# A change to a kernel

A Trainium2 kernel in raw Bass. Each change is traced through the code before it is run; then its result is given, and at the end why.

## The inputs

From the reference program:

~~~python
kernel_name = 'mk_early_fusion_embed_d1_tok_img256_r4_931b13'
~~~

The reference program's inputs, by name, type and shape:

~~~text
x: float32 [64, 1, 84, 84]
x_txt: int32 [64, 128]
L0_tok_weight: float32 [1600, 64]
L0_tok_bias: float32 [64]
L0_txt_leaf_ids: int32 [2048, 8]
L0_txt_op_ids: int32 [2048, 7]
L0_txt_comp_emb: float32 [256, 64]
L0_txt_op_emb: float32 [64, 64]
L0_txt_W_bin: float32 [192, 64]
L0_txt_b_bin: float32 [64]
L0_txt_gamma: float32 [64]
L0_txt_beta: float32 [64]
L0_attn_w_qkv: float32 [192, 64]
L0_attn_b_qkv: float32 [192]
L0_attn_w_proj: float32 [64, 64]
L0_attn_b_proj: float32 [64]
L0_attn_scale: float32 []
L0_attn_riem_scale: float32 []
L0_attn_grassman_scale: float32 []
L0_attn_bn_gamma: float32 [24]
L0_attn_bn_beta: float32 [24]
L0_attn_bn_mean: float32 [24]
L0_attn_bn_var: float32 [24]
L0_attn_conv_w: float32 [8, 24]
L0_attn_conv_b: float32 [8]
L0_ffn_Wr: float32 [64, 8]
L0_ffn_W1s: float32 [64, 256]
L0_ffn_b1s: float32 [256]
L0_ffn_W2s: float32 [256, 64]
L0_ffn_b2s: float32 [64]
L0_ffn_W1p: float32 [8, 64, 256]
L0_ffn_b1p: float32 [8, 256]
L0_ffn_W2p: float32 [8, 256, 64]
L0_ffn_b2p: float32 [8, 64]
~~~

## The kernel

This version passes the check below. Parts that the changes do not touch are left out, as marked.

~~~python
from contextlib import ExitStack
import concourse.bass as bass
from concourse import mybir
F32 = mybir.dt.float32
BF16 = mybir.dt.bfloat16
I32 = mybir.dt.int32
ACT = mybir.ActivationFunctionType
ALU = mybir.AluOpType
AX = mybir.AxisListType
P = 128
D = 64
B = 64
PAIRS = B // 2
TXT, TOK = 128, 5
N = TXT + TOK
# ... lines 16 to 20 left out
GROUPS = [range(j, min(j + 3, TILES)) for j in range(0, TILES, 3)]
NG = len(GROUPS)
PH, PW, SW, PX = 64, 25, 12, 84
STRUCTS, LEAVES, INNER = 2048, 8, 7
OPS, VOCAB = 64, 256
ST = STRUCTS // P
TS = ST // 2
LEAFC, OPC = LEAVES * P, INNER * P
EXPERTS, FF = 8, 256
# ... lines 30 to 35 stand in the diff
    eng.wait_ge(sem, value)
def within(t, lo, hi):
    return not isinstance(t, int) or lo <= t < hi
def slots(eng, first, lo, hi, last, step, body):
    for t in range(first, lo):
        body(t, t % step)
    assert (hi - lo) % step == 0
    with eng.Fori(0, (hi - lo) // step) as i:
        for u in range(step):
            body(step * i + (lo + u), (lo + u) % step)
    for t in range(hi, last):
        body(t, t % step)
# ... lines 48 to 50 left out
    def step(self, ins):
        ins.then_inc(self.sem, 1)
        self.count += 1
        self.eng.wait_ge(self.sem, self.count)
def build(nc, a, out):
    ctx = ExitStack()
    with ctx:
        ctx.enter_context(nc.allow_non_contiguous_dma(reason="strided loads of weights and indices"))
        def sb(name, shape, dt=F32):
            return ctx.enter_context(nc.sbuf_tensor(name, shape, dt))
        def sem(name):
            return ctx.enter_context(nc.semaphore(name))
        bank = [ctx.enter_context(nc.psum_tensor(f"bank{i}", [P, 512], F32)) for i in range(8)]
        root_dram = nc.dram_tensor("root_table", [STRUCTS, D], F32, kind="Internal").ap()
        ident = sb("ident", [P, P])
        ident2 = sb("ident2", [P, D])
        group_of = sb("group_of", [P, G])
        head_of = sb("head_of", [P, H])
        lane_of = sb("lane_of", [P, 8])
        group_ones = sb("group_ones", [P, P])
        ones_row = sb("ones_row", [1, P])
        ones_col = sb("ones_col", [P, 1])
# ... lines 73 to 76 left out
        h_txt = sb("h_txt", [P, B, D])
        h_tok = sb("h_tok", [2 * TOK, PAIRS, D])
        hn_t = sb("hn_t", [P, PAIRS, N])
# ... lines 80 to 85 left out
        wp_pair = sb("wp_pair", [P, P])
        wp_both = sb("wp_both", [P, D])
        wr_both = sb("wr_both", [P, EXPERTS])
        wr_pair = sb("wr_pair", [P, 2, EXPERTS])
        b_qkv = sb("b_qkv", [P, 3])
# ... lines 91 to 100 stand in the diff
        bn_inv = sb("bn_inv", [3 * H, 4])
        conv_a = sb("conv_a", [3 * H, H])
        pick_sq = sb("pick_sq", [3 * H, P])
        pick_lin = sb("pick_lin", [3 * H, D])
# ... lines 105 to 111 left out
        router = sb("router", [P, B, EXPERTS])
        router_tok = sb("router_tok", [2 * TOK, PAIRS, EXPERTS])
# ... lines 114 to 116 left out
        def carver():
            at = [0]
            def carve(shape, dt=F32, parts=P):
                n = 1
                for s in shape:
                    n *= s
                words = n if dt != BF16 else (n + 1) // 2
                v = arena[0:parts, at[0]:at[0] + words]
                at[0] += words
                assert at[0] <= ARENA, at[0]
                if dt != F32:
                    v = v.bitcast(dt)
                names = "abcde"[:len(shape)]
                if len(shape) > 1:
                    v = v.rearrange(f"p ({' '.join(names)}) -> p {' '.join(names)}",
                                    **dict(zip(names, shape)))
                return v
            carve.used = at
            return carve
        one = carver()
# ... lines 137 to 168 left out
        one.at_txt = one.used[0]
# ... lines 170 to 180 left out
        hn_txt = one([B, D])
        hn_tok = one([PAIRS, D], F32, 2 * TOK)
        ln_sq = xs.rearrange("p a b -> p (a b)")[:, 0:B * D].rearrange("p (a b) -> p a b", a=B)
        st_txt = [one([2, D]) for _ in range(2)]
        st_tok = [one([2, D], F32, 2 * TOK) for _ in range(2)]
        hs = [one([NP]) for _ in range(2)]
# ... lines 187 to 192 stand in the diff
        ym = qr([H, 3 * HD, HD])
        yt = qr([H * 3 * HD * (HD - 1)])
        qsd = qr([H])
# ... lines 196 to 232 left out
        hs2 = [two([N]) for _ in range(2)]
        tk10 = [two([2, TOK]) for _ in range(2)]
        three = carver()
        rt_m = three([B])
        rt_w = three([B, EXPERTS])
# ... lines 238 to 246 stand in the diff
            if name not in E:
                E[name] = sem(name)
            return E[name]
# ... lines 250 to 252 left out
        def ln_slice(g):
# ... lines 254 to 258 left out
            parts, n = r.stop, c.stop - c.start
# ... lines 260 to 263 left out
        def weights(dve, ch):
# ... lines 265 to 271 left out
            for b in range(2):
                half, cols = slice(b * D, b * D + D), slice(b * D, b * D + D)
# ... lines 274 to 277 left out
                nc.vector.tensor_copy(wv_pair[half, cols], turned[2][half])
                nc.vector.tensor_copy(wp_pair[half, cols], turned[3][half])
                nc.vector.tensor_copy(wqk_top[:, b, :], turned[b])
                nc.vector.tensor_copy(wr_pair[half, b, :], wr_both[half, :])
            nc.vector.tensor_copy(wp_both[:, :], turned[3])
            nc.vector.tensor_copy(conv_x[:, :].rearrange("c (b o k) -> c b o k", b=2, o=H),
# ... lines 284 to 289 stand in the diff
            nc.vector.tensor_scalar(conv_a[:, :], conv_t[:, :], bn_inv[:, 2:3], score_scale[:, :], ALU.mult, ALU.mult)
            ch.step(nc.vector.tensor_tensor(bn_inv[:, 3:4], bn[:, 2:3], bn_inv[:, 2:3], ALU.mult))
            nc.vector.tensor_tensor(bn_inv[:, 3:4], bn[:, 1:2], bn_inv[:, 3:4], ALU.subtract).then_inc(ev("conv_ready"), 1)
            dve.wait_ge(ev("conv_mm"), 1)
            nc.vector.tensor_copy(lin_a[:, :], bank[6][0:D, 8:16])
            ch.step(nc.vector.tensor_copy(score_c[:, 0:1], bank[6][:, 16:17]))
# ... lines 296 to 298 left out
            nc.vector.scalar_tensor_tensor(score_c[:, 1:2], lane_of[:, 7:8], MASKED, score_c[:, 0:1], ALU.mult,
                                           ALU.add).then_inc(ev("weights_ready"), 1)
        def factorise(dve):
            cs = ev("qr_chain")
            n = [0]
            def step(ins):
                ins.then_inc(cs, 1)
                n[0] += 1
                dve.wait_ge(cs, n[0])
# ... lines 308 to 313 left out
            last = nc.vector.tensor_tensor(
                ym[:, :, HD:2 * HD, :], bank[1][:, :].rearrange("p (t h c) -> p h t c", t=QB, h=H),
                b_top[:, :].rearrange("p (h c) -> p h c", h=H).unsqueeze(2).to_broadcast([P, H, QB, HD]), ALU.add)
            for c in range(QB):
# ... lines 318 to 330 left out
                last = nc.vector.tensor_tensor(ym[:, :, :, c + 1:], ym[:, :, :, c + 1:], tmp, ALU.subtract)
# ... lines 332 to 352 left out
            for q in range(2):
                v = bank[2 + q][:, :].rearrange("p (i x b t) -> p b t x i", i=4, x=2, b=2)
                for b in range(2):
                    half = slice(b * D, b * D + D)
                    nc.vector.tensor_copy(bases[half, :, :, 4 * q:4 * q + 4], v[half, b]).then_inc(ev("bases_ready"), 1)
        def attention_dve(dve, s, u):
            p1 = 1 - u
            a, b1, b2 = within(s, 0, PAIRS), within(s - 1, 0, PAIRS), within(s - 2, 0, PAIRS)
            prep = within(s + 1, 0, PAIRS)
            def scores(j):
# ... lines 363 to 367 left out
                parts = [[i for i in GROUPS[j] if i < masked], [i for i in GROUPS[j] if i >= masked]]
# ... lines 369 to 436 left out
            if b2:
# ... lines 438 to 442 left out
                for b in range(2):
                    half, src = slice(b * D, b * D + D), slice(TXT + b * TOK, TXT + b * TOK + TOK)
# ... lines 445 to 448 left out
            if b2:
# ... lines 450 to 452 left out
                nc.vector.tensor_copy(router_tok[:, bass.ds(t, 1), :],
                                      bank[7][0:2 * TOK, 2 * EXPERTS:3 * EXPERTS].unsqueeze(1)).then_inc(ev("router_out"), 1)
            scores(4)
            if b1:
                dve.wait_ge(ev("exp_done"), s)
                need(dve, ev("av_done"), s - 1)
                nc.vector.tensor_reduce(es, ll[p1].rearrange("p t n -> p n t"), AX.X, ALU.add).then_inc(ev("es_ready"), 1)
            scores(5)
            if b1:
# ... lines 462 to 466 left out
                for b in range(2):
                    half = slice(b * D, b * D + D)
                    ins = nc.vector.tensor_tensor(ot5[half, b, :], bank[4][half, TXT:N], rec[half, TXT:N], ALU.mult)
                ins.then_inc(ev("ot_ready"), 1)
        def route(dve):
            dve.wait_ge(ev("hn2_ready"), PAIRS)
            dve.wait_ge(ev("router_out"), PAIRS)
            ch = Chain(dve, ev("route_chain"))
            for i, (r, x) in enumerate(ROUTES()):
                parts, n = r.shape[0], r.shape[1]
# ... lines 477 to 479 left out
                nc.vector.tensor_tensor(x, r, m.unsqueeze(2).to_broadcast(full), ALU.subtract).then_inc(ev("rt_shifted"), 1)
# ... lines 481 to 487 left out
                other, own = x.unsqueeze(2).to_broadcast(square), x.unsqueeze(3).to_broadcast(square)
                nc.vector.tensor_tensor(gt, other, own, ALU.is_gt)
                ch.step(nc.vector.tensor_tensor(eq, other, own, ALU.is_equal))
                ch.step(nc.vector.tensor_tensor(eq, eq, earlier[0:parts].unsqueeze(1).to_broadcast(square), ALU.mult))
                ch.step(nc.vector.tensor_tensor(gt, gt, eq, ALU.add))
                ch.step(nc.vector.tensor_reduce(rank, gt, AX.X, ALU.add))
# ... lines 494 to 519 stand in the diff
            tl = ev("tree_loaded")
            loads = [
                (ids_raw[:, 0:LEAFC], a["leaf_ids"].rearrange("(t s) l -> t (s l)", t=ST)),
                (ids_raw[:, LEAFC:], a["op_ids"].rearrange("(t s) l -> t (s l)", t=ST)),
# ... lines 524 to 532 left out
            for dst, src in loads:
                sp.dma_start(dst, src).then_inc(tl, 16)
            kl = ev("tok_loaded")
            x = a["x"].rearrange("b c h w -> (b c) h w")
            sp.dma_start(xs[0:PH], x[:, 0:PH, :].rearrange("b h w -> h b w")).then_inc(kl, 16)
            sp.dma_start(xs[PH:P, :, 0:PX - 1], x[:, 0:PH, 1:PX].rearrange("b h w -> h b w")).then_inc(kl, 16)
            w = a["tok_weight"].rearrange("(h w) d -> h w d", h=PH)
            sp.dma_start(wt[0:PH], w[:, 0:PW:2, :]).then_inc(kl, 16)
            sp.dma_start(wt[PH:P, 0:PW // 2, :], w[:, 1:PW:2, :]).then_inc(kl, 16)
            for b in range(2):
                sp.dma_start(btok[b * D:b * D + D], a["tok_bias"].rearrange("(d o) -> d o", o=1)).then_inc(kl, 16)
            wl = ev("weights_loaded")
            n = [0]
            def load(dst, src):
                sp.dma_start(dst, src).then_inc(wl, 16)
                n[0] += 1
            for b in range(2):
                load(wn[:, 0:3, b, :], a["w_qkv"].rearrange("(s c) d -> c s d", s=3))
                load(wn[:, 3, b, :], a["w_proj"])
                half = slice(b * D, b * D + D)
                for s in range(3):
                    load(b_qkv[half, s:s + 1], a["b_qkv"][s * D:s * D + D].rearrange("(d o) -> d o", o=1))
# ... lines 555 to 570 stand in the diff
            for i, name in enumerate(["scale", "riem_scale", "grassman_scale"]):
                load(score_scale[i * H:i * H + H, :], a[name].partition_broadcast(H))
            load(cb_row[:, :], a["conv_b"].rearrange("(o c) -> o c", o=1))
            assert n[0] == WLOADS, n[0]
            def store_roots(s, _):
                if within(s - 2, 0, TS):
                    need(sp, ev("roots_ready"), s - 1)
                    sp.dma_start(root_dram.rearrange("(i u s) d -> i s u d", u=2, s=P)[s - 2], lv_g[2]).then_inc(
                        ev("roots_stored"), 16)
            slots(sp, 0, 2, TS, TS + 2, 1, store_roots)
            def diag(s, u):
                t, par = s + 1, 1 - u
                if within(t, 0, PAIRS):
                    sp.wait_ge(ev("k_copied"), t + 1)
                    if isinstance(t, int) and t < 2:
                        sp.wait_ge(ev("blocks_zero"), 2)
                    for g in range(G):
                        r = slice(8 * g, 8 * g + 8)
                        sp.dma_start(kbd[par][r, :, g, :], kk[par][r, :, :]).then_inc(ev("k_diag"), 16)
                    if isinstance(t, int) and t == 0:
                        sp.wait_ge(ev("v_copied"), 1)
                    else:
                        sp.wait_ge(ev("vt_done"), NVT * t)
                    for g in range(G):
                        r = slice(8 * g, 8 * g + 8)
                        sp.dma_start(vbt[r, g, :], vv[par][r, :]).then_inc(ev("v_diag"), 16)
# ... lines 597 to 603 stand in the diff
                sp.dma_start(pairs_out[t, 1, 0:TOK, :], yo[2][TOK:2 * TOK, :]).then_inc(ev("out_stored"), 16)
            slots(sp, 0, 2, PAIRS, PAIRS, 2, store)
            sp.wait_ge(ev("out_stored"), 64 * PAIRS)
        @block.gpsimd
        def _(pool):
            ch = Chain(pool, ev("pool_chain"))
# ... lines 610 to 623 left out
            diagonal(ident[:, :], [[-1, P]]).then_inc(ev("ident_ready"), 1)
# ... lines 625 to 630 left out
            pool.wait_ge(ev("earlier_ones"), 1)
            nc.gpsimd.affine_select(out=earlier[:, :, :], in_=earlier[:, :, :], compare_op=ALU.is_gt, fill=0.0,
                                    base=0, pattern=[[1, EXPERTS], [-1, EXPERTS]], channel_multiplier=0)
            for z in (wk_dup, wqk_pair, wr_pair):
# ... lines 635 to 643 stand in the diff
                pool.wait_ge(ev(f"normed{level}"), s + 1)
                if level < 2:
                    need(pool, ev(f"kids{level}"), s)
                else:
                    need(pool, ev("roots_stored"), 16 * s)
                nc.gpsimd.tensor_tensor(lv_g[level], lv_h[level], gamma_bc.unsqueeze(1).to_broadcast(shape),
                                        ALU.mult).then_inc(ev(f"gained{level}"), 1)
                pool.wait_ge(ev(f"gained{level}"), s + 1)
                nc.gpsimd.tensor_tensor(lv_g[level], lv_g[level], beta_bc.unsqueeze(1).to_broadcast(shape),
                                        ALU.add).then_inc(ev(f"leveled{level}" if level < 2 else "roots_raw" if first else "roots_ready"), 1)
# ... lines 654 to 666 left out
            for b in range(B):
                nc.gpsimd.indirect_dma_start(
                    out=h_txt[:, b, :], out_offset=None, in_=root_dram,
                    in_offset=bass.IndirectOffsetOnAxis(ap=txt_idx[:, b:b + 1], axis=0)).then_inc(
# ... lines 671 to 677 left out
            def attention(s, u):
                t, par = s + 1, 1 - u
                if within(t, 0, PAIRS):
# ... lines 681 to 686 left out
                    nc.gpsimd.tensor_tensor(mkx[par], bases[:, bass.ds(t, 1), 1, :].to_broadcast([P, H, HD]),
                                            head_of[:, :].unsqueeze(2).to_broadcast([P, H, HD]),
                                            ALU.mult).then_inc(ev("mq_ready"), 1)
# ... lines 690 to 701 left out
        def _(act):
# ... lines 703 to 750 left out
            nc.scalar.activation(tok_t.rearrange("p a b -> p (a b)"), bank[0][:, 0:PAIRS * TOK], ACT.Gelu,
                                 bias=btok).then_inc(ev("tok_gelu"), 1)
# ... lines 753 to 761 left out
            def first(s, u):
# ... lines 763 to 769 left out
                if within(s - 1, 0, PAIRS):
                    act.wait_ge(ev("hs_ready"), s)
                    nc.scalar.activation(hn_t[:, bass.ds(s - 1, 1), :], hs[1 - u][:, 0:N].unsqueeze(1),
                                         ACT.Identity).then_inc(ev("hn_t_ready"), 1)
# ... lines 774 to 777 left out
            def attention(s, u):
                t1, p1 = s + 1, 1 - u
# ... lines 780 to 784 left out
                def turned(r):
# ... lines 786 to 788 left out
                    nc.scalar.activation(vbd[u][:, VTS[r].start:VTS[r].stop, :],
                                         bank[5][:, 0:n * P].rearrange("p (a b) -> p a b", a=n),
                                         ACT.Identity).then_inc(ev("vt_copied"), 1)
                for j in range(NG):
# ... lines 793 to 795 left out
                    if within(t1, 0, PAIRS):
                        if j == 0:
                            act.wait_ge(ev("q_mm"), t1 + 1)
                            need(act, ev("lg_done"), NG * (t1 - 1))
                            nc.scalar.activation(qq[p1].rearrange("p a b -> p (a b)"), bank[6][:, 0:2 * N], ACT.Identity,
                                                 bias=b_qkv[:, 0:1]).then_inc(ev("q_copied"), 1)
                        if j == 1:
                            act.wait_ge(ev("v_mm"), t1 + 1)
                            need(act, ev("v_diag"), 16 * G * (t1 - 1))
                            nc.scalar.activation(vv[p1][:, 0:N], bank[6][:, 0:N], ACT.Identity,
                                                 bias=b_qkv[:, 2:3]).then_inc(ev("v_copied"), 1)
                            act.wait_ge(ev("p_mm"), t1 + 1)
                            need(act, ev("q2_mm"), t1 - 1)
                            nc.scalar.activation(pm[p1][D:P].rearrange("p a b -> p (a b)"), bank[5][D:P, 0:P],
                                                 ACT.Identity).then_inc(ev("p_copied"), 1)
                        if j == 2:
                            act.wait_ge(ev("q2_mm"), t1 + 1)
                            nc.scalar.activation(qq[p1][D:P].rearrange("p a b -> p (a b)"), bank[6][D:P, 0:2 * N],
                                                 ACT.Identity).then_inc(ev("q2_ready"), 1)
# ... lines 815 to 817 left out
                    if j == 4 and within(s - 1, 0, PAIRS):
                        act.wait_ge(ev("sub_done"), s)
                        nc.scalar.activation(ll[p1], ll[p1], ACT.Exp).then_inc(ev("exp_done"), 1)
                    if j == 4 and within(s, 0, PAIRS):
                        turned(2)
                        turned(3)
                    if j == 5 and within(s, 0, PAIRS):
# ... lines 825 to 847 stand in the diff
            dve.wait_ge(ev("tree_loaded"), 160)
            dve.wait_ge(ev("ident_ready"), 1)
            nc.vector.tensor_copy(ids_all[:, 0:LEAFC].rearrange("t (l s) -> t l s", l=LEAVES),
# ... lines 851 to 865 left out
            nc.vector.tensor_tensor(comp, comp, comp_st[:, 0, :].unsqueeze(2).to_broadcast([P, 2, D]),
                                    ALU.subtract).then_inc(ev("comp_centred"), 1)
            dve.wait_ge(ev("comp_sq"), 1)
            nc.vector.tensor_reduce(comp_st[:, 1, :], comp_sq, AX.X, ALU.add).then_inc(ev("comp_var"), 1)
# ... lines 870 to 896 left out
            def pick_ids(s, u):
                if not isinstance(s, int) or 2 * s + u > 0:
                    dve.wait_ge(ev("ids_bc"), 2 * s + u)
                nc.vector.tensor_scalar(ids_one, ids_all, ident[0:ST, bass.ds(2 * s + u, 1)], None,
                                        ALU.mult).then_inc(ev("ids_picked"), 1)
# ... lines 902 to 952 left out
            for g in range(5):
# ... lines 954 to 964 left out
                nc.vector.tensor_tensor(w["hn"], w["hn"], w["r"].unsqueeze(2).to_broadcast(w["shape"]),
                                        ALU.mult).then_inc(ev("hn_ready"), 1)
# ... lines 967 to 969 left out
            def first(s, u):
                p1 = 1 - u
# ... lines 972 to 980 left out
                if within(s - 1, 0, PAIRS):
# ... lines 982 to 985 left out
                    nc.vector.tensor_tensor(qkt[p1], bank[4 + p1][0:TOK, 0:2 * P].rearrange("p (a b) -> p a b", a=2),
                                            b_qk_rows[0:TOK, :].unsqueeze(1).to_broadcast([TOK, 2, P]),
                                            ALU.add).then_inc(ev("qk_ready"), 1)
                if within(s - 2, 0, PAIRS):
                    dve.wait_ge(ev("gram_mm"), s - 1)
                    shape = [P, 2, G, HD]
                    nc.vector.tensor_tensor(gm[u], bank[6 + u][:, 0:2 * P].rearrange("p (a g b) -> p a g b", a=2, g=G),
                                            group_of[:, :].unsqueeze(1).unsqueeze(3).to_broadcast(shape),
                                            ALU.mult).then_inc(ev("gm_ready"), 1)
                    dve.wait_ge(ev("gm_ready"), s - 1)
                    for x in range(2):
                        half = slice(x * D, x * D + D)
# ... lines 998 to 1003 left out
            for x in range(2):
                for b in range(2):
                    half = slice(b * D, b * D + D)
# ... lines 1007 to 1016 left out
                nc.vector.memset(qq[par], 0.0)
                nc.vector.memset(pm[par], 0.0)
            nc.vector.memset(vbt, 0.0).then_inc(ev("blocks_zero"), 1)
# ... lines 1020 to 1026 stand in the diff
            pe.wait_ge(ev("ident_ready"), 1)
            pe.wait_ge(ev("comp_ready"), 1)
            for v in range(2):
                pe.transpose(bank[0][:, v * P:v * P + P], comp_d[:, v, :, :].rearrange("p c d -> p (c d)"), ident[:, :])
            pe.transpose(bank[0][0:D, 256:256 + OPS], op_raw, ident[0:OPS, 0:OPS]).then_inc(ev("comp_turned"), 1)
            pe.wait_ge(ev("comp_copied"), 1)
            for side in range(2):
                half = slice(side * D, side * D + D)
# ... lines 1035 to 1037 left out
            mm(bank[2][0:OPS, 0:D], ones_row[:, 0:OPS], bc_row, start=False, stop=True).then_inc(ev("tables"), 1)
# ... lines 1039 to 1063 left out
            def turn(level, s, dst):
# ... lines 1065 to 1067 left out
                else:
                    pe.wait_ge(ev("kids0_copied"), min(s + 2, TS) if isinstance(s, int) else s + 2)
# ... lines 1070 to 1106 left out
            for b in range(2):
                for c in range(steps):
                    last = c == steps - 1
                    rows = slice(0, PH if last else P)
# ... lines 1111 to 1129 left out
            def first(s, u):
                p1 = 1 - u
# ... lines 1132 to 1168 left out
            def attention(s, u):
                t1, p1 = s + 1, 1 - u
# ... lines 1171 to 1183 left out
                def mixed(j):
# ... lines 1185 to 1188 left out
                    for i, tile in enumerate(GROUPS[j]):
                        cols = slice(i * N, i * N + N)
# ... lines 1191 to 1208 left out
                for j in range(NG):
# ... lines 1210 to 1234 left out
                    if j == 1 and b1:
# ... lines 1236 to 1238 left out
                        pe.transpose(bank[7][0:TOK, P:2 * P], mxv[:, TXT:N], ident[:, :]).then_inc(ev("t1_done"), 1)
                    if j == 2 and b1:
                        pe.wait_ge(ev("mn_ready"), s)
                        pe.transpose(bank[7][:, 0:TXT], mnx.rearrange("p a b -> p (a b)"), ident[:, :])
                        pe.transpose(bank[7][:, TXT:N], mnx5.rearrange("p a b -> p (a b)"),
                                     ident[0:TOK, 0:TOK]).then_inc(ev("t2_done"), 1)
                    if j == 2 and prep:
                        pe.wait_ge(ev("p_copied"), t1 + 1)
                        pe.wait_ge(ev("v_copied"), t1 + 1)
# ... lines 1248 to 1251 left out
                    if j == 3 and b2:
                        pe.wait_ge(ev("hn2_rows"), s - 1)
                        pe.wait_ge(ev("sub_done"), min(s, PAIRS) if isinstance(s, int) else s)
                        pe.transpose(bank[7][:, 0:TXT], hn2.rearrange("p a b -> p (a b)"), ident[:, :])
                        pe.transpose(bank[7][:, TXT:TXT + 2 * TOK], hn2k.rearrange("p a b -> p (a b)"),
                                     ident[0:2 * TOK, 0:2 * TOK]).then_inc(ev("t4a_done"), 1)
# ... lines 1258 to 1273 left out
                if b1:
# ... lines 1275 to 1283 left out
                    mm(bank[7][:, 0:P], ot[:, 0:TXT], wp_pair[:, :], start=True, stop=False)
                    mm(bank[7][:, 0:P], ones_row[:, :], bp_row[:, :, :].rearrange("p a b -> p (a b)"), start=False, stop=True)
                    mm(bank[7][0:2 * TOK, P:P + D], ot5.rearrange("p a b -> p (a b)"), wp_both[:, :], start=True, stop=False)
                    mm(bank[7][0:2 * TOK, P:P + D], ones_row[:, 0:2 * TOK], bp_row[:, 0, :], start=False,
                       stop=True).then_inc(ev("pr_done"), 1)
# ... lines 1289 to 1331 stand in the diff
_OUTS = [((B, N, D), "float32")]
_PREFIXES = ("L0_tok_", "L0_txt_", "L0_attn_", "L0_ffn_")
def _short(name):
    for p in _PREFIXES[1:]:
# ... lines 1336 to 1356 left out
~~~

## The check

Each version is built for the chip and then run in the instruction-level simulator with its race detector on. The run must end, and the outputs must be finite and agree with the reference within bounds. A version can fail by a data race, a semaphore race, a deadlock, NaN or inf, wrong values, a read of memory that it has not written, or a refusal by the build. The simulator fills memory that was never written with NaN and refuses most reads of bytes that still belong to an earlier tile.

## Change 1, to the kernel above

~~~diff
--- before.py
+++ after.py
@@ -30,6 +30,7 @@
 CH = (EXPERTS + 1) * FF // P
 EPS = 1e-5
 MASKED = -1.0e30
+HG = 4
 def need(eng, sem, value):
     if isinstance(value, int) and value <= 0:
         return
@@ -91,10 +92,13 @@
         b_qk_rows = sb("b_qk_rows", [P, P])
         b_top = sb("b_top", [P, D])
         bp_row = sb("bp_row", [1, 2, D])
-        w1_pad = sb("w1_pad", [P, 2, EXPERTS + 1, FF])
+        w1_split = sb("w1_split", [P, 3, EXPERTS + 1, FF], BF16)
         w2_s = sb("w2_s", [P, EXPERTS + 1, 2, D])
         b1_col = sb("b1_col", [P, EXPERTS + 1, 2])
-        b2_row = sb("b2_row", [1, EXPERTS + 1, D])
+        b2_rows = sb("b2_rows", [D, D])
+        b2_split = sb("b2_split", [D, 3, D], BF16)
+        b2s_col = sb("b2s_col", [P, 1])
+        sel_e = sb("sel_e", [D, EXPERTS, P], BF16)
         conv_t = sb("conv_t", [3 * H, H])
         bn = sb("bn", [3 * H, 4])
         score_scale = sb("score_scale", [3 * H, 1])
@@ -187,6 +191,9 @@
         qkn = [one([2, P]) for _ in range(2)]
         qkt = [one([2, P], F32, TOK) for _ in range(2)]
         gm = [one([2, G, HD]) for _ in range(2)]
+        b2_r = one([D], F32, D)
+        w1_f = hn_txt.rearrange("p a b -> p (a b)")[:, 0:(EXPERTS + 1) * FF].rearrange("p (e f) -> p e f", f=FF)
+        w1_r = carver()([EXPERTS + 1, FF])
         qr = carver()
         gall = qr([HD, 2, 2, PAIRS])
         top = qr([2, HD, 2, 2, PAIRS])
@@ -238,9 +245,19 @@
         rt_gt = three([B, EXPERTS, EXPERTS])
         rt_eq = three([B, EXPERTS, EXPERTS])
         rt_rank = three([B, EXPERTS])
-        hg = [three([2 * N]) for _ in range(6)]
-        t8 = [three([EXPERTS, D]) for _ in range(3)]
-        ysum = [three([D]) for _ in range(3)]
+        rt_16 = three([B, EXPERTS], BF16)
+        wsp = three([B, 4, EXPERTS])
+        wsp_tok = three([PAIRS, 4, EXPERTS], F32, 2 * TOK)
+        st_w = [three([2, D]) for _ in range(2)]
+        st_wk = [three([2, 4 * EXPERTS], F32, 2 * TOK) for _ in range(2)]
+        mt = [three([2, N], BF16, D) for _ in range(2)]
+        dup = three([2, P])
+        x12 = [three([2 * N], BF16) for _ in range(2)]
+        x13 = [three([2 * N], BF16) for _ in range(2)]
+        x_r = three([2 * N])
+        hg = [three([2, 2 * N]) for _ in range(HG)]
+        yt_sb = three([N])
+        yk = three([2, TOK])
         yo = [three([D]) for _ in range(3)]
         E = {}
         def ev(name):
@@ -284,6 +301,16 @@
                                   conv_t[:, :].unsqueeze(1).unsqueeze(3).to_broadcast([3 * H, 2, H, 8]))
             nc.vector.tensor_copy(cb_x[:, :].rearrange("c (b o k) -> c b o k", b=2, o=H),
                                   cb_row[:, :].unsqueeze(1).unsqueeze(3).to_broadcast([1, 2, H, 8]))
+            ch.step(nc.vector.tensor_copy(w1_split[:, 0], w1_f))
+            ch.step(nc.vector.tensor_tensor(w1_r, w1_f, w1_split[:, 0], ALU.subtract))
+            ch.step(nc.vector.tensor_copy(w1_split[:, 1], w1_r))
+            nc.vector.tensor_tensor(w1_split[0:D, 2], w1_r[0:D], w1_split[0:D, 1], ALU.subtract)
+            nc.vector.tensor_copy(w1_split[D:P, 2], w1_split[D:P, 0])
+            ch.step(nc.vector.tensor_copy(b2_split[:, 0], b2_rows[:, :]))
+            ch.step(nc.vector.tensor_tensor(b2_r, b2_rows[:, :], b2_split[:, 0], ALU.subtract))
+            ch.step(nc.vector.tensor_copy(b2_split[:, 1], b2_r))
+            nc.vector.tensor_tensor(b2_split[:, 2], b2_r, b2_split[:, 1], ALU.subtract)
+            nc.vector.tensor_copy(sel_e[:, :, :], lane_of[0:D, :].unsqueeze(2).to_broadcast([D, EXPERTS, P]))
             dve.wait_ge(ev("bn_std"), 1)
             ch.step(nc.vector.reciprocal(bn_inv[:, 1:2], bn_inv[:, 0:1]))
             ch.step(nc.vector.tensor_tensor(bn_inv[:, 2:3], bn_inv[:, 1:2], bn[:, 0:1], ALU.mult))
@@ -494,26 +521,77 @@
                 ch.step(nc.vector.tensor_scalar(rank, rank, 2.0, None, ALU.is_lt))
                 ch.step(nc.vector.tensor_tensor(x, x, rank, ALU.mult))
                 normalise(r)
-        def combine(dve, t, u):
-            rows = [slice(0, P), slice(0, P), slice(0, 2 * TOK)]
-            dve.wait_ge(ev("y_mm"), t + 1)
-            for i, r in enumerate(rows):
-                w = router[:, bass.ds(2 * t + i, 1), :] if i < 2 else router_tok[:, bass.ds(t, 1), :]
-                nc.vector.tensor_tensor(t8[i][r], bank[3 + i][r, :].rearrange("p (e d) -> p e d", e=EXPERTS),
-                                        w.rearrange("p a e -> p (a e)").unsqueeze(2).to_broadcast([r.stop, EXPERTS, D]),
-                                        ALU.mult).then_inc(ev("y_weighted"), 1)
-            dve.wait_ge(ev("y_weighted"), 3 * t + 3)
-            for i, r in enumerate(rows):
-                nc.vector.tensor_reduce(ysum[i][r], t8[i][r].rearrange("p e d -> p d e"), AX.X,
-                                        ALU.add).then_inc(ev("y_summed"), 1)
-            dve.wait_ge(ev("y_summed"), 3 * t + 3)
-            for i, r in enumerate(rows):
-                nc.vector.tensor_tensor(ysum[i][r], ysum[i][r], bank[6][r, i * D:i * D + D], ALU.add).then_inc(ev("y_shared"), 1)
-            dve.wait_ge(ev("y_shared"), 3 * t + 3)
-            need(dve, ev("out_stored"), 64 * t)
-            for i, r in enumerate(rows):
-                h = h_txt[:, bass.ds(2 * t + i, 1), :] if i < 2 else h_tok[:, bass.ds(t, 1), :]
-                nc.vector.tensor_tensor(yo[i][r], ysum[i][r], h.rearrange("p a d -> p (a d)"), ALU.add).then_inc(ev("y_out"), 1)
+                pieces, h = (wsp, wsp_tok)[i], rt_16[0:parts, 0:n]
+                ch.step(nc.vector.memset(pieces[:, :, 3, :], 0.0))
+                for k in range(2):
+                    ch.step(nc.vector.tensor_copy(h, r))
+                    ch.step(nc.vector.tensor_copy(pieces[:, :, k, :], h))
+                    ch.step(nc.vector.tensor_tensor(r, r, pieces[:, :, k, :], ALU.subtract))
+                ch.step(nc.vector.tensor_copy(pieces[:, :, 2, :], r))
+            for v in (*mt, yk, dup):
+                nc.vector.memset(v, 0.0)
+            nc.vector.memset(x_r, 0.0)
+            ch.step(nc.vector.memset(yt_sb, 0.0))
+            for b in range(2):
+                for c in range(2):
+                    half = slice(b * D, b * D + D)
+                    ins = nc.vector.tensor_copy(dup[half, b, c * D:c * D + D], ident[half, half])
+            ins.then_inc(ev("weights_split"), 1)
+            dve.wait_ge(ev("weights_split"), 1)
+        def combine(dve, s, u):
+            t1, p1 = s + 1, 1 - u
+            if within(s - 1, 0, PAIRS):
+                dve.wait_ge(ev("y_mm"), s)
+                need(dve, ev("y_turned"), s - 1)
+                nc.vector.tensor_scalar(yt_sb, bank[5][:, 0:N], b2s_col[:, :], None, ALU.add)
+                for b in range(2):
+                    half = slice(b * D, b * D + D)
+                    ins = nc.vector.tensor_scalar(yk[half, b, :], bank[5][half, TXT:N], b2s_col[half, :], None, ALU.add)
+                ins.then_inc(ev("y_copied"), 1)
+            for e in range(EXPERTS):
+                if within(s, 0, PAIRS):
+                    dve.wait_ge(ev("mask_mm"), EXPERTS * s + e + 1)
+                    dve.wait_ge(ev("gelu_done"), CH * s + 2 * e + 2)
+                    nc.vector.tensor_tensor(hg[e % HG], hg[e % HG],
+                                            bank[4 + 2 * (e % 2)][:, 0:2 * N].unsqueeze(1).to_broadcast([P, 2, 2 * N]),
+                                            ALU.mult).then_inc(ev("weighted"), 1)
+                if e == 1 and within(s - 1, 0, PAIRS):
+                    dve.wait_ge(ev("y_turned"), s)
+                    need(dve, ev("out_stored"), 64 * (s - 1))
+                    nc.vector.tensor_copy(yo[2][0:2 * TOK], bank[7][0:2 * TOK, P:P + D])
+                    for b in range(2):
+                        ins = nc.vector.tensor_tensor(
+                            yo[b], bank[7][:, b * D:b * D + D],
+                            h_txt[:, bass.ds(2 * (s - 1) + b, 1), :].rearrange("p a d -> p (a d)"), ALU.add)
+                    ins.then_inc(ev("y_added"), 1)
+                    dve.wait_ge(ev("y_added"), s)
+                    nc.vector.tensor_tensor(yo[2][0:2 * TOK], yo[2][0:2 * TOK],
+                                            h_tok[:, bass.ds(s - 1, 1), :].rearrange("p a d -> p (a d)"),
+                                            ALU.add).then_inc(ev("y_out"), 1)
+                if e == 3 and within(t1, 0, PAIRS):
+                    dve.wait_ge(ev("w_turned2"), t1 + 1)
+                    need(dve, ev("mask_mm"), EXPERTS * (t1 - 1))
+                    need(dve, ev("y_mm"), t1 - 1)
+                    for b in range(2):
+                        rows = slice(32 * b, 32 * b + 32)
+                        nc.vector.tensor_copy(mt[p1][rows, b, 0:TXT], bank[7][rows, 0:TXT])
+                        ins = nc.vector.tensor_copy(mt[p1][rows, b, TXT:N],
+                                                    bank[7][rows, TXT + b * TOK:TXT + b * TOK + TOK])
+                    ins.then_inc(ev("mt_ready"), 1)
+                if e == 4 and within(t1, 0, PAIRS):
+                    dve.wait_ge(ev("x_mm"), t1 + 1)
+                    need(dve, ev("w1_done"), CH * (t1 - 1))
+                    xd = bank[3][:, 0:2 * N]
+                    nc.vector.tensor_copy(x12[p1], xd).then_inc(ev("x_piece"), 1)
+                    dve.wait_ge(ev("x_piece"), 4 * t1 + 1)
+                    nc.vector.tensor_copy(x13[p1][0:D], x12[p1][0:D])
+                    nc.vector.tensor_tensor(x_r, xd, x12[p1], ALU.subtract).then_inc(ev("x_piece"), 1)
+                    dve.wait_ge(ev("x_piece"), 4 * t1 + 2)
+                if e == 5 and within(t1, 0, PAIRS):
+                    nc.vector.tensor_copy(x12[p1][D:P], x_r[D:P]).then_inc(ev("x_piece"), 1)
+                    dve.wait_ge(ev("x_piece"), 4 * t1 + 3)
+                    nc.vector.tensor_tensor(x13[p1][D:P], x_r[D:P], x12[p1][D:P], ALU.subtract).then_inc(ev("x_piece"), 1)
+                    dve.wait_ge(ev("x_piece"), 4 * t1 + 4)
         block = ctx.enter_context(nc.Block())
         @block.sync
         def _(sp):
@@ -555,16 +633,17 @@
                 load(b_top[half, :], a["b_qkv"][b * D:b * D + D].partition_broadcast(D))
                 load(bp_row[:, b, :], a["b_proj"].rearrange("(o d) -> o d", o=1))
                 load(wr_both[half, :], a["Wr"])
-                load(w1_pad[half, b, 0:EXPERTS, :], a["W1p"].rearrange("e d f -> d e f"))
-                load(w1_pad[half, b, EXPERTS, :], a["W1s"])
+                load(w1_f[half, 0:EXPERTS, :], a["W1p"].rearrange("e d f -> d e f"))
+                load(w1_f[half, EXPERTS, :], a["W1s"])
+                load(b2s_col[half, :], a["b2s"].rearrange("(d o) -> d o", o=1))
             load(b_qk_rows[:, :], a["b_qkv"][0:P].partition_broadcast(P))
             for c in range(2):
                 load(w2_s[:, 0:EXPERTS, c, :], a["W2p"][:, c * P:c * P + P, :].rearrange("e f d -> f e d"))
                 load(w2_s[:, EXPERTS, c, :], a["W2s"][c * P:c * P + P, :])
                 load(b1_col[:, 0:EXPERTS, c], a["b1p"][:, c * P:c * P + P].rearrange("e f -> f e"))
                 load(b1_col[:, EXPERTS, c:c + 1], a["b1s"][c * P:c * P + P].rearrange("(f o) -> f o", o=1))
-            load(b2_row[:, 0:EXPERTS, :], a["b2p"].rearrange("(o e) d -> o e d", o=1))
-            load(b2_row[:, EXPERTS, :], a["b2s"].rearrange("(o d) -> o d", o=1))
+            for i in range(D // EXPERTS):
+                load(b2_rows[i * EXPERTS:(i + 1) * EXPERTS, :], a["b2p"])
             load(conv_t[:, :], a["conv_w"].rearrange("o c -> c o"))
             for i, name in enumerate(["bn_gamma", "bn_beta", "bn_mean", "bn_var"]):
                 load(bn[:, i:i + 1], a[name].rearrange("(c o) -> c o", o=1))
@@ -597,7 +676,7 @@
             slots(sp, -1, 5, PAIRS - 1, PAIRS + 2, 2, diag)
             pairs_out = out.rearrange("(t b) n d -> t b n d", b=2)
             def store(t, u):
-                sp.wait_ge(ev("y_out"), 3 * (t + 1))
+                sp.wait_ge(ev("y_out"), t + 1)
                 for b in range(2):
                     sp.dma_start(pairs_out[t, b, TOK:N, :], yo[b]).then_inc(ev("out_stored"), 16)
                 sp.dma_start(pairs_out[t, 0, 0:TOK, :], yo[2][0:TOK, :]).then_inc(ev("out_stored"), 16)
@@ -635,9 +714,7 @@
                 nc.gpsimd.memset(z[:, :, :], 0.0)
             nc.gpsimd.memset(wv_pair[:, :], 0.0)
             nc.gpsimd.memset(tok_m, 0.0)
-            ch.step(nc.gpsimd.memset(wp_pair[:, :], 0.0))
-            ch.step(nc.gpsimd.memset(w1_pad[D:P, 0, :, :], 0.0))
-            nc.gpsimd.memset(w1_pad[0:D, 1, :, :], 0.0).then_inc(ev("zeros_ready"), 1)
+            nc.gpsimd.memset(wp_pair[:, :], 0.0).then_inc(ev("zeros_ready"), 1)
             def affine(level, s):
                 shape = [P, 8 >> level, D]
                 first = isinstance(s, int) and s == 0
@@ -825,23 +902,32 @@
                         turned(4)
                 if within(s - 2, 0, PAIRS):
                     act.wait_ge(ev("hs2_ready"), s - 1)
-                    t = bass.ds(s - 2, 1)
-                    nc.scalar.activation(hn_t[0:D, t, :], hs2[u][0:D, :].unsqueeze(1), ACT.Identity)
-                    nc.scalar.activation(hn_t[D:P, t, TOK:N], hs2[u][D:P, 0:TXT].unsqueeze(1), ACT.Identity)
-                    nc.scalar.activation(hn_t[D:P, t, 0:TOK], hs2[u][D:P, TXT:N].unsqueeze(1),
+                    nc.scalar.activation(hn_t[:, bass.ds(s - 2, 1), :], hs2[u].unsqueeze(1),
                                          ACT.Identity).then_inc(ev("hn2_ready"), 1)
             act.wait_ge(ev("blocks_zero"), 2)
             slots(act, -1, 5, PAIRS - 1, PAIRS + 2, 2, attention)
             for i, (r, x) in enumerate(ROUTES()):
                 act.wait_ge(ev("rt_shifted"), i + 1)
                 nc.scalar.activation(x, x, ACT.Exp).then_inc(ev("rt_exp"), 1)
-            def experts(t, u):
+            def experts(s, u):
+                t1, p1 = s + 1, 1 - u
                 for c in range(CH):
-                    act.wait_ge(ev("w1_done"), CH * t + c + 1)
-                    need(act, ev("w2_done"), CH * t + c - 5)
-                    nc.scalar.activation(hg[c % 6], bank[c % 3][:, 0:2 * N], ACT.Gelu,
-                                         bias=b1_col[:, c // 2, c % 2:c % 2 + 1]).then_inc(ev("gelu_done"), 1)
-            slots(act, 0, 2, PAIRS, PAIRS, 2, experts)
+                    if within(s, 0, PAIRS):
+                        act.wait_ge(ev("w1_done"), CH * s + c + 1)
+                        if c % 2 == 0:
+                            need(act, ev("w2_done"), (EXPERTS + 1) * s + c // 2 + 1 - HG)
+                        nc.scalar.activation(hg[c // 2 % HG][:, c % 2], bank[c % 3][:, 0:2 * N], ACT.Gelu,
+                                             bias=b1_col[:, c // 2, c % 2:c % 2 + 1]).then_inc(ev("gelu_done"), 1)
+                    if c == 1 and within(t1, 0, PAIRS):
+                        need(act, ev("w_turned2"), t1 - 1)
+                        if isinstance(t1, int) and t1 == 0:
+                            act.wait_ge(ev("weights_split"), 1)
+                        nc.scalar.activation(st_w[p1], wsp[:, bass.ds(2 * t1, 2)].rearrange(
+                            "p a b c -> p (a b c)").unsqueeze(1).to_broadcast([P, 2, D]), ACT.Identity)
+                        nc.scalar.activation(st_wk[p1],
+                                             wsp_tok[:, bass.ds(t1, 1)].rearrange("p a b c -> p a (b c)").to_broadcast(
+                                                 [2 * TOK, 2, 4 * EXPERTS]), ACT.Identity).then_inc(ev("w_staged"), 1)
+            slots(act, -1, 3, PAIRS - 1, PAIRS + 1, 2, experts)
         @block.vector
         def _(dve):
             ch = Chain(dve, ev("dve_chain"))
@@ -1020,7 +1106,7 @@
             dve.wait_ge(ev("blocks_zero"), 2)
             slots(dve, -1, 5, PAIRS - 1, PAIRS + 2, 2, lambda s, u: attention_dve(dve, s, u))
             route(dve)
-            slots(dve, 0, 2, PAIRS, PAIRS, 2, lambda t, u: combine(dve, t, u))
+            slots(dve, -1, 3, PAIRS - 1, PAIRS + 1, 2, lambda s, u: combine(dve, s, u))
         @block.tensor
         def _(pe):
             mm = nc.tensor.matmul
@@ -1289,43 +1375,68 @@
             slots(pe, -1, 5, PAIRS - 1, PAIRS + 2, 2, attention)
             pe.wait_ge(ev("hn2_ready"), PAIRS)
             pe.wait_ge(ev("router_out"), PAIRS)
-            outs = [(bank[3], slice(0, P), slice(0, TXT)), (bank[4], slice(0, P), slice(N + TOK, 2 * N)),
-                    (bank[5], slice(0, 2 * TOK), slice(TXT, TXT + 2 * TOK))]
-            def experts(t, u):
+            pe.wait_ge(ev("weights_split"), 1)
+            def experts(s, u):
+                t1, p1 = s + 1, 1 - u
                 def up(c):
-                    need(pe, ev("gelu_done"), CH * t + c - 2)
-                    for b in range(2):
-                        ins = mm(bank[c % 3][:, b * N:b * N + N], w1_pad[:, b, c // 2, (c % 2) * P:(c % 2) * P + P],
-                                 hn_t[:, bass.ds(t, 1), :].rearrange("p a b -> p (a b)"), start=True, stop=True)
+                    if c == 0:
+                        pe.wait_ge(ev("x_piece"), 4 * s + 4)
+                    need(pe, ev("gelu_done"), CH * s + c - 2)
+                    for k, x in enumerate((x12, x12, x13)):
+                        ins = mm(bank[c % 3][:, 0:2 * N], w1_split[:, k, c // 2, (c % 2) * P:(c % 2) * P + P],
+                                 x[u], start=k == 0, stop=k == 2)
                     ins.then_inc(ev("w1_done"), 1)
-                def down(c):
-                    pe.wait_ge(ev("gelu_done"), CH * t + c + 1)
-                    e = c // 2
-                    if c == 0:
-                        need(pe, ev("y_shared"), 3 * t)
-                        for o, r, cols in outs:
-                            mm(o[r, :], ones_row[:, r], b2_row[:, 0:EXPERTS, :].rearrange("p a b -> p (a b)"),
-                               start=True, stop=False, skip_group_check=True)
-                    for o, r, cols in outs:
-                        ins = mm(o[r, e * D:e * D + D], hg[c % 6][:, cols], w2_s[:, e, c % 2, :], start=False,
-                                 stop=c == 2 * EXPERTS - 1, skip_group_check=True)
+                def masks(e):
+                    if e == 0:
+                        pe.wait_ge(ev("mt_ready"), s + 1)
+                    need(pe, ev("weighted"), EXPERTS * s + e - 1)
+                    mm(bank[4 + 2 * (e % 2)][:, 0:2 * N], sel_e[:, e, :], mt[u].rearrange("p a b -> p (a b)"),
+                       start=True, stop=True).then_inc(ev("mask_mm"), 1)
+                def down(e):
+                    if e < EXPERTS:
+                        pe.wait_ge(ev("weighted"), EXPERTS * s + e + 1)
+                    else:
+                        pe.wait_ge(ev("gelu_done"), CH * s + CH)
+                    if e == 0:
+                        need(pe, ev("y_copied"), s)
+                    for c in range(2):
+                        for b in range(2):
+                            ins = mm(bank[5][b * D:b * D + D, 0:N], w2_s[:, e, c, :], hg[e % HG][:, c, b * N:b * N + N],
+                                     start=e == 0 and c == 0, stop=e == EXPERTS and c == 1)
+                        for k in range(3 if e == c == 0 else 0):
+                            for b in range(2):
+                                mm(bank[5][b * D:b * D + D, 0:N], b2_split[:, k, :], mt[u][:, b, :], start=False, stop=False)
                     ins.then_inc(ev("w2_done"), 1)
-                for c in range(CH + 2):
-                    if c < CH:
-                        up(c)
-                    if 2 <= c < 2 * EXPERTS + 2:
-                        down(c - 2)
-                pe.wait_ge(ev("gelu_done"), CH * t + CH)
-                for i, (o, r, cols) in enumerate(outs):
-                    reg = bank[6][r, i * D:i * D + D]
-                    mm(reg, ones_row[:, r], b2_row[:, EXPERTS, :], start=True, stop=False)
-                    for c in range(2 * EXPERTS, CH):
-                        ins = mm(reg, hg[c % 6][:, cols], w2_s[:, EXPERTS, c % 2, :], start=False, stop=c == CH - 1)
-                    if i == 2:
-                        ins.then_inc(ev("y_mm"), 1)
-                        mm(bank[7][0:1, 0:1], ones_row[:, 0:1], ones_col[0:1, :], start=True, stop=True).then_inc(ev("w2_done"), 2)
-            slots(pe, 0, 2, PAIRS, PAIRS, 2, experts)
-WLOADS = 2 * 10 + 1 + 2 * 4 + 2 + 1 + 4 + 3 + 1
+                    if e == EXPERTS:
+                        mm(bank[5][:, 2 * N:2 * N + 1], ident[:, :], ones_col[:, :], start=True, stop=True).then_inc(ev("y_mm"), 1)
+                for e in range(EXPERTS + 3):
+                    if within(s, 0, PAIRS):
+                        if e <= EXPERTS:
+                            up(2 * e)
+                            up(2 * e + 1)
+                        if e < EXPERTS:
+                            masks(e)
+                    if e == 0 and within(s - 1, 0, PAIRS):
+                        pe.wait_ge(ev("y_copied"), s)
+                        pe.wait_ge(ev("mt_ready"), min(s + 1, PAIRS) if isinstance(s, int) else s + 1)
+                        pe.transpose(bank[7][:, 0:P], yt_sb[:, 0:TXT], ident[:, :])
+                        mm(bank[7][0:2 * TOK, P:P + D], yk.rearrange("p a b -> p (a b)"), ident2[:, :],
+                           start=True, stop=True).then_inc(ev("y_turned"), 1)
+                    if e == 3 and within(t1, 0, PAIRS):
+                        pe.wait_ge(ev("w_staged"), t1 + 1)
+                        need(pe, ev("y_out"), t1 - 1)
+                        pe.transpose(bank[7][:, 0:TXT], st_w[p1].rearrange("p a b -> p (a b)"), ident[:, :])
+                        pe.transpose(bank[7][0:D, TXT:TXT + 2 * TOK], st_wk[p1].rearrange("p a b -> p (a b)"),
+                                     ident[0:2 * TOK, 0:2 * TOK]).then_inc(ev("w_turned2"), 1)
+                        need(pe, ev("x_piece"), 4 * t1)
+                        for b in range(2):
+                            ins = mm(bank[3][:, b * N:b * N + N], dup[:, b, :],
+                                     hn_t[:, bass.ds(t1, 1), :].rearrange("p a b -> p (a b)"), start=True, stop=True)
+                        ins.then_inc(ev("x_mm"), 1)
+                    if within(s, 0, PAIRS) and e >= 2:
+                        down(e - 2)
+            slots(pe, -1, 3, PAIRS - 1, PAIRS + 1, 2, experts)
+WLOADS = 2 * 11 + 1 + 2 * 4 + 8 + 1 + 4 + 3 + 1
 NVT = -(-TILES // 4)
 VTS = [range(r, min(r + 4, TILES)) for r in range(0, TILES, 4)]
 ID_PARTS = ((0, 512), (512, 1024), (1024, 1024 + 448), (1024 + 448, LEAFC + OPC))
~~~

### Trace

1. Hunks in order.
- Constants: `HG = 4`.
- SBUF: `w1_pad` and `b2_row` go; `w1_split`, `b2_rows`, `b2_split`, `b2s_col`, `sel_e` come.
- Arena: `b2_r`, `w1_f` (over `hn_txt`), `w1_r` (offset 0), and a new list in `three`.
- `weights`: the bf16 splits, `sel_e`.
- `route`: pieces into `wsp`, `wsp_tok`; memsets; `dup`; `weights_split`.
- `combine`: rewritten; banks 3 to 7.
- SP: loads, and `y_out` counted by 1.
- Pool: `w1_pad` memsets gone, `zeros_ready` moved.
- ACT: one `hn_t` copy; `experts` stages weights.
- PE: `experts` rewritten; `WLOADS`.

2. Load count. Each b now has 1+1+3+1+1+1+2+1 = 11. Then 1, 2*4, D//EXPERTS = 8, 1, 4, 3, 1, exactly the new `WLOADS` terms. `b2_rows` receives 8 times 8 rows, so all 64 rows are written.

3. Space. `w1_pad` was 2*9*256*4 = 18432 bytes; `w1_split` is 3*9*256*2 = 13824. `b2_row` was 2304; `b2_rows`, `b2_split`, `b2s_col` and `sel_e` are 256+384+4+2048 = 2692. The direct buffers shrink. `three` needs about 9280 words for `rt_*` and about 7000 for the new tiles, near 16300. `ARENA` is in omitted lines; its assert cannot be evaluated.

4. Pool. Does `zeros_ready` still cover the earlier memsets? The increment is on the last memset of that list. The skill's PSUM page calls this queue strict FIFO, while its GPSIMD page warns that cores do not wait for each other. An instruction's completion needs all eight cores, and each core runs its share in order, so the last memset's completion covers the earlier ones.

5. Split of W1. Slot 0 is w1 in both halves, slot 1 is w2 in both, slot 2 is w3 on top and w1 below. `x12` is x1 over x2, `x13` is x1 over x3. The three matmuls give x1w1+x2w1, x1w2+x2w2, x1w3+x3w1: the main products are all present. Each step that reads a previous result follows a `ch.step`. Do `w1_f` and `w1_r` cross another user of the arena? `w1_f` is 2304 of the 4096 words of `hn_txt`. The call of `weights` and the tiles of `one` at offset 0 are in omitted lines; nothing printed shows a conflict.

6. Copy of x. `dup[half, b, c*D:...]` puts half b of `hn_t` on both output halves, into bank 3 columns b*N. ACT now writes `hn_t` in one order for both halves, text then tokens, which matches `mt` and `yk`. Bank 3 is rewritten only after `x_piece` 4*t1, both reads done. DVE rewrites `x12[p1]` after `w1_done` 18*(t1-1), which is all of pair t1-2. x_piece rises four per pair, and `up(0)` waits 4*s+4. Each in-place overwrite of `x12[D:P]` follows the wait for 4*t1+2.

7. Routing weights. `wsp` is [128,64,4,8]; a pair gives 2*32 = 64 words, duplicated to 128. After the transpose, row 32b+8k+e is piece k of expert e. `mt` takes rows 32b for b only; the others stay zero from the memset. `sel_e[p,e,:]` is `lane_of[p,e]`, named for p mod 8, so the matmul sums the pieces. Piece 3 is zeroed. The token transpose has 64 rows from `st_wk` [10,2,32], columns TXT+5b, matching. `b2_split` rows are b2p[p mod 8], so the bias term is the weighted b2p. The shared bias comes from `b2s_col`. `lane_of` is filled by omitted lines.

8. PSUM groups. Bank 5 has start at e=0, c=0 for each half. M=64 occupies two quadrants, and the skill's PSUM page limits the clear to the written quadrants, so b=1 does not clear b=0. The bias matmuls come after both starts. The final one-column matmul clears bits but not data, after all sums. Banks 0 to 2 hold a three-matmul group each, with a bank reused only after `gelu_done` of c-3; 18 is a multiple of 3. Masks use banks 4 and 6, with `weighted` for e-2 awaited.

9. Slots of `hg`. For pair s, e=8 uses slot 0, and pair s+1, e=0 uses slot 0 again. ACT waits w2_done >= 9(s+1)+1-4 = 9s+6, but the last reader, `down(8)`, makes it 9s+9. Is this a race? ACT also waits `w1_done` 18(s+1)+1. PE issues `down(8)` at e=10 of trip s and `up(0)` afterwards; the skill's TensorE page states that matmuls complete in program order. That `w1_done` therefore proves that `down(8)` has finished. Within a pair, e=4 awaits 9s+1 (down 0) and e=8 awaits 9s+5 (down 4). The suspicion closes.

10. Bank 7. At e=0 of trip s PE overwrites it after `mt_ready` s+1, all `mt` reads done. DVE reads outputs after `y_turned` s. At e=3 PE waits `y_out` t1-1 = s, after DVE's reads. DVE reads for `mt` after `w_turned2` t1+1. Last trip s=32: `mt_ready` is min(33,32) = 32, reachable.

11. Bank 5 hand-over. DVE waits `y_mm` s; `down(0)` waits `y_copied` s. `yt_sb` and `yk` are rewritten after `y_turned` s-1. The unused half of `yk` is zero.

12. Deadlock, first trip s=-1: ACT stages after `weights_split`; PE turns at e=3; DVE fills `mt` at e=3 and splits x at e=4 and 5. Middle trip: PE e=3 needs `y_out` s, DVE's e=1 work, which needs `weighted` 1 and `y_turned`, issued at PE e=0 to 1. DVE e=4 needs mask 4 and gelu 10; ACT c=8 needs down(0), issued at e=2. PE `down(0)` needs `y_copied`, produced at the start of DVE's trip. No cycle. The rolled loop covers 3 to 30, an even count of 28, with u = 1 first, matching -1.

13. Stores. y_out is 1 per pair, SP waits t+1; DVE waits `out_stored` 64*(s-1), all stores of pair s-2. `y_added` precedes the last add, so `yo[0]` and `yo[1]` are ready. Operands: each DVE instruction has at most one PSUM tensor, PSUM writes are PE fp32, bf16 tiles are in SBUF.

14. Setup reads. `weights_split` follows `wsp` and `dup` on DVE's queue and gates PE and ACT. It also follows `rt_exp`, so ACT has left the attention phase before the new tiles are used.

15. Nothing printed fails. The riskiest access is ACT's write of `hg[0]` for the next pair while `down(8)` could still read it, closed by `act.wait_ge(ev("w1_done"), CH * s + c + 1)` and PE order. The remaining doubt is the arena overlays of step 5 and the arena size of step 3. The forecast is a pass.

Verdict before the run: it passes the check (chance of passing: 77 in 100).

### Result

The version passed the check.

## Why change 1 passed

A near version deadlocked:

~~~text
DeadlockException: Deadlock detected!
simulate(): machine quiescent with 44 timeline(s) still parked — deadlock:
  core 0 I-2030: parked on SemWait { wait: SyncWait { sync_type: semaphore, id: 196, ant_name: Some("w1_done"), wait_mode: sem_ge_imm, wait_value: Some(45), wait_reg: None }, receive_overhead_ns: 4 }
  core 0 I-4046: parked on SemWait { wait: SyncWait { sync_type: semaphore, id: 112, ant_name: Some("out_stored"), wait_mode: sem_ge_imm, wait_value: Some(64), wait_reg: None }, receive_overhead_ns: 7 }
[cut]
~~~

From that version to this one:

~~~diff
--- before.py
+++ after.py
@@ -677,5 +677,5 @@
             pairs_out = out.rearrange("(t b) n d -> t b n d", b=2)
             def store(t, u):
-                sp.wait_ge(ev("y_out"), 3 * (t + 1))
+                sp.wait_ge(ev("y_out"), t + 1)
                 for b in range(2):
                     sp.dma_start(pairs_out[t, b, TOK:N, :], yo[b]).then_inc(ev("out_stored"), 16)
~~~

The count on `y_out` could most easily have broken. `combine` now increments it once per pair, on the last add into `yo[2]`, and `store` matches with `sp.wait_ge(ev("y_out"), t + 1)`. Since `y_added` is awaited first, that one increment covers all three `yo` tiles.

The near version kept `3 * (t + 1)`. `store(0)` then asks for 3, but `y_out` is 1 after trip s=1. In trip s=2 the Vector queue reaches `need(dve, ev("out_stored"), 64 * (s - 1))`, which is 64. This is the message's `out_stored` wait. Only `store(0)` could deliver that 64, and it is waiting for `y_out`, so the cycle is closed.

The other printed wait follows. At e=3 of trip 2 the Tensor queue needs `y_out` 2 and stops after `up(7)`, with `w1_done` at 18*2+8 = 44. ACT at c=8 waits for 18*2+8+1 = 45, the value printed. Matching these ids to engines is likely, from the values; the message names no engine.

The deciding rule comes from the code and the message: a wait must not exceed what can be incremented before the waiter's own output is needed. With `t + 1`, `store(0)` runs after `y_out` 1 and its four stores give 64. The version passes in the simulator; on a chip it is not run.

The trace in hindsight. The forecast was right. Step 13 decided it: "y_out is 1 per pair, SP waits t+1", with `out_stored` 64*(s-1) for the stores of pair s-2.

Step 12 is false in "which needs `weighted` 1": before the e=1 work the Vector queue waits `mask_mm` 8s+2 and `gelu_done` 18s+4; it has no wait on `weighted`. Its no-cycle argument also leaves out the `out_stored` edge, where the near version stuck.

Step 3 is low in "near 16300": the printed tiles of `three` are 9280 + 7495 = 16775 words. It left `ARENA` open, and step 5 left the overlays open; both rested on left-out lines. The pass settles the size assert and, for the simulator, the overlays. Step 7 rested on left-out lines for `lane_of`; the values passed.

To carry over. When a change merges several semaphore increments per trip into one, recompute every wait on that semaphore in all queues, and follow the buffer-return wait (here `out_stored`) through the first trip where it is nonzero.
